# A change to a kernel

A Trainium2 kernel in raw Bass. Each change is traced through the code before it is run; then its result is given, and at the end why.

## The inputs

From the reference program:

~~~python
kernel_name = 'mk_adj_ffn_d2_adj_r2_7a9acd'
~~~

The reference program's inputs, by name, type and shape:

~~~text
x: float32 [64, 128, 128]
adj: float32 [64, 128, 128]
nodemask: float32 [64, 128]
L0_gnn_weight: float32 [128, 128]
L0_gnn_bias: float32 [128]
L0_ffn_router_w: float32 [8, 128]
L0_ffn_w1: float32 [8, 128, 128]
L0_ffn_b1: float32 [8, 128]
L0_ffn_w2: float32 [8, 128, 128]
L0_ffn_b2: float32 [8, 128]
L1_gnn_W: float32 [128, 128]
L1_gnn_b: float32 [128]
L1_gnn_a1: float32 [128]
L1_gnn_a2: float32 [128]
L1_gnn_att_b: float32 []
L1_ffn_Wr: float32 [128, 8]
L1_ffn_br: float32 [8]
L1_ffn_W1: float32 [8, 128, 256]
L1_ffn_b1: float32 [8, 256]
L1_ffn_W2: float32 [8, 256, 128]
L1_ffn_b2: float32 [8, 128]
L1_ffn_gamma: float32 [128]
L1_ffn_beta: float32 [128]
~~~

## The kernel

This version passes the check below. Parts that the changes do not touch are left out, as marked.

~~~python
import concourse.bass as bass
from concourse import mybir
from contextlib import ExitStack
fp32 = mybir.dt.float32
fp16 = mybir.dt.float16
int32 = mybir.dt.int32
ALU = mybir.AluOpType
ACT = mybir.ActivationFunctionType
AX = mybir.AxisListType
class Count:
    def __init__(self, sem, free=0):
        self.sem, self.free = sem, free
    def wait(self, eng, n):
        eng.wait_ge(self.sem, n + self.free)
class Chain:
    def __init__(self, eng, sem, base=0):
        self.eng, self.sem, self.base, self.n = eng, sem, base, 0
    def __call__(self, ins):
        self.n += 1
        ins.then_inc(self.sem, 1)
        self.eng.wait_ge(self.sem, self.base + self.n)
def graph_network(nc, x, adj, nodemask, g0_w, g0_b, f0_router, f0_w1, f0_b1, f0_w2, f0_b2,
                  g1_w, g1_b, g1_a1, g1_a2, g1_attb, f1_wr, f1_br, f1_w1, f1_b1, f1_w2, f1_b2,
                  gamma, beta, out):
    B, N, D = x.shape
    E = f0_router.shape[0]
    F = f1_w1.shape[2]
    HALVES = F // D
    T = 4
    GW = T * N
    G = B // T
    CAPACITY = float(-(-B * N * 5 // (4 * E)))
    EPS = 1e-5
    WS = 64.0
    BIG = -3.0e38
    ctx = ExitStack()
    with ctx:
        def sb(name, shape, dt=fp32):
            return ctx.enter_context(nc.sbuf_tensor(name, shape, dt))
        credits = []
        def count(name, free=0):
            c = Count(ctx.enter_context(nc.semaphore(name)), free)
            if free:
                credits.append(c)
            return c
        def sem(name):
            return ctx.enter_context(nc.semaphore(name))
        X = sb("X", [128, B * D])
# ... lines 49 to 52 left out
        XN = sb("XN", [128, 2, GW])
        ZT = sb("ZT", [128, 2, GW])
# ... lines 55 to 60 left out
        ident = sb("ident", [128, 128])
        ident16 = sb("ident16", [128, 128], fp16)
        ones = sb("ones", [128, 128])
        selector = sb("selector", [128, E, 128], fp16)
        rank = sb("rank", [128, E])
        two_ones = sb("two_ones", [128, 128], fp16)
        rows_in = sb("rows_in", [128, 128])
        cols = sb("cols", [128, 128])
        g0w = sb("g0w", [128, D])
        g0b = sb("g0b", [128, D])
        g1w = sb("g1w", [128, D])
        g1b = sb("g1b", [128, D])
        avec = sb("avec", [128, 4])
        attb = sb("attb", [128, 1])
        wr = sb("wr", [128, E])
        br = sb("br", [B, E])
        gam = sb("gam", [128, D])
        bet = sb("bet", [128, D])
        epst = sb("epst", [128, 1])
        router_h = sb("router_h", [128, E], fp16)
        router_l = sb("router_l", [128, E], fp16)
        raw = sb("raw", [128, 2 * E * D + 2 * E * F])
        w1raw = raw[:, 0:E * D]
        w2raw = raw[:, E * D:2 * E * D]
        m1raw = raw[:, 2 * E * D:2 * E * D + E * F]
        m2raw = raw[:, 2 * E * D + E * F:]
        w1h, w1l = sb("w1h", [128, E * D], fp16), sb("w1l", [128, E * D], fp16)
        w2h, w2l = sb("w2h", [128, E * D], fp16), sb("w2l", [128, E * D], fp16)
        m1h, m1l = sb("m1h", [128, E * F], fp16), sb("m1l", [128, E * F], fp16)
        b2raw = sb("b2raw", [128, D])
        b2w = sb("b2w", [128, D], fp16)
        b2t = sb("b2t", [128, D], fp16)
        mb1raw = XTl[:, :].bitcast(fp32)[0:64, E * D:E * D + E * F]
        mb1 = sb("mb1", [128, E * F], fp16)
        mb2 = sb("mb2", [E, D])
        mbt = XTh[0:64, 0:E * F]
        wTh, wTl = sb("wTh", [128, D], fp16), sb("wTl", [128, D], fp16)
        v12 = sb("v12", [128, 2])
        v1h, v1l = sb("v1h", [128, 128], fp16), sb("v1l", [128, 128], fp16)
        v2h, v2l = sb("v2h", [128, 128], fp16), sb("v2l", [128, 128], fp16)
        att_const = sb("att_const", [128, 1])
        lg = [ZT[:, 0, :], sb("gates", [128, B * E]), ZT[:, 1, :], adj_in[:, 3, :]]
        small = [sb(f"small{i}", [128, B]) for i in range(3)]
        cpad = sb("cpad", [128, 2, T, 128], fp16)
        cT = sb("cT", [128, 2, GW], fp16)
        h32 = adj_in
        hc32 = ZT
        hh = sb("hh", [128, 4, GW], fp16)
        hl = sb("hl", [128, 4, GW], fp16)
        def in_raw(k, n=2):
            return raw[:, k * GW:(k + n) * GW].rearrange("p (a c) -> p a c", a=n)
        sig, att, H = in_raw(0), in_raw(2), in_raw(4)
        U = in_raw(6)
        frac = sb("frac", [128, 2, 3 * T])
        xsum = sb("xsum", [128, B])
        r = [sb(f"r{i}", [B, E]) for i in range(6)]
        rc = [sb(f"rc{i}", [B, 1]) for i in range(8)]
        diag = sb("diag", [B, 4, B])
        gate = sb("gate", [128, 4, B])
        index = sb("index", [128, 2 * B], int32)
        mix = sb("mix", [B, 2, E])
        mixT = sb("mixT", [E, 2, B])
        b2sum = sb("b2sum", [128, D], fp16)
        b2high = sb("b2high", [128, D], fp16)
        pick = sb("pick", [128, B], fp16)
        hT = sb("hT", [128, 4, 2 * F])
        PS = ctx.enter_context(nc.psum_tensor("PS", [128, 8, 512], fp32))
        def bank(i):
            return PS[:, i, :]
        def tile(t, b, n=1, w=128):
            return t[:, bass.ds(b * w, n * w)]
        vec = sem("vec_own")
        scl = sem("act_own")
        pool = sem("pool_own")
        weights_loaded = sem("weights_loaded")
        big_loaded = sem("big_loaded")
        mid_high = sem("mid_high")
        late_high = sem("late_high")
        late_low = sem("late_low")
        ident_made = sem("ident_made")
        prep_pe = sem("prep_pe")
        prep_hi = sem("prep_hi")
# ... lines 143 to 165 left out
        logits_made = sem("logits_made")
# ... lines 167 to 194 left out
        n4_act = count("n4_act")
        n4_dve = count("n4_dve")
        n4_turned = count("n4_turned", 2)
        n4_kept = count("n4_kept", 2)
        n4h_saved = count("n4h_saved")
        n4l_saved = count("n4l_saved", 2)
        route_pe = sem("route_pe")
        route_dve = sem("route_dve")
# ... lines 203 to 219 left out
        CG = 4
        CB = CG * T
        CHUNKS = B // CB
        block = ctx.enter_context(nc.Block())
        @block.sync
        def _(sp):
# ... lines 226 to 231 left out
            with sp.Fori(0, G // 4) as it:
                for q in range(4):
                    g = it * 4 + q
                    adj_turned.wait(sp, it * 4 + (q - 3))
                    sp.dma_start(adj_in[:, q, :].rearrange("p (t d) -> p t d", t=T),
                                 adj[bass.ds(g * T, T), :, :].rearrange("t p d -> p t d")).then_inc(group_loaded[q], 16)
            for dst, src in (
                    (w1raw.rearrange("p (e f) -> p e f", e=E), f0_w1.rearrange("e d f -> d e f")),
# ... lines 240 to 252 left out
        SMALL, BIG_LOADS = 16 * (15 + 1 + 3 + 2), 16 * 4
        @block.gpsimd
        def _(g_):
# ... lines 256 to 270 left out
            def add_row(g, row):
                return g_.tensor_tensor(tile(X, g, 1, GW).rearrange("p (t d) -> p t d", t=T),
                                        tile(X, g, 1, GW).rearrange("p (t d) -> p t d", t=T),
                                        row[:, :].unsqueeze(1).broadcast_to([128, T, D]), ALU.add)
# ... lines 275 to 281 left out
            with g_.Fori(0, G // 2) as it:
                for p in range(2):
                    g = it * 2 + p
                    n2_act.wait(g_, g + 1)
                    n2_dve.wait(g_, g + 1)
                    g_.tensor_tensor(tile(X, g, 1, GW), tile(X, g, 1, GW), XN[:, p, :], ALU.add).then_inc(n2_added.sem, 1)
            with g_.Fori(0, G * E // 8) as it:
                for k in range(8):
# ... lines 290 to 294 left out
            def attend(g, p):
                sig_ready.wait(g_, g + 1)
                att_used.wait(g_, g - 1)
                g_.tensor_tensor(att[:, p, :], sig[:, p, :], tile(adjT, g, 1, GW), ALU.mult).then_inc(att_ready.sem, 1)
            def residual(g, p):
                u_saved.wait(g_, g + 1)
                g_.tensor_tensor(tile(X, g, 1, GW), U[:, p, :], tile(X, g, 1, GW), ALU.add).then_inc(x3_ready.sem, 1)
            g_.wait_ge(adj_masked, G)
            attend(0, 0)
# ... lines 304 to 310 left out
            with g_.Fori(0, G // 2) as it:
                for p in range(2):
                    g = it * 2 + p
                    n4_act.wait(g_, g + 1)
                    n4_dve.wait(g_, g + 1)
                    add_row(g, bet).then_inc(xb_ready.sem, 1)
            def fetch(g, p):
                n4l_saved.wait(g_, g + 1)
                f_made.wait(g_, (g - 1) * T)
                for dst, src in ((hh, XTh), (hl, XTl)):
                    ins = g_.tensor_copy(dst[:, p, :], tile(src, g, 1, GW))
                ins.then_inc(x_fetched.sem, 1)
# ... lines 323 to 326 left out
        def _(act):
            own = Chain(act, scl)
            def load(dst, src):
                act.dma_start(dst, src).then_inc(weights_loaded, 16)
# ... lines 331 to 350 left out
            def sqrt(k):
                act.wait_ge(moments, k)
                act.activation(ln_a[:, :], ln_c[:, :], ACT.Sqrt, bias=epst[:, :]).then_inc(sqrt_done, 1)
            def norm(dst, g, ready, rows=range(T)):
                for j in rows:
                    ins = act.activation(dst[:, j * D:(j + 1) * D], X[:, bass.ds(g * GW + j * D, D)], ACT.Identity,
                                         bias=nmr[:, bass.ds(g * T + j, 1)], scale=rstd[:, bass.ds(g * T + j, 1)])
                ins.then_inc(ready.sem, 1)
            act.wait_ge(weights_loaded, SMALL)
            act.wait_ge(ident_made, 1)
            own(act.activation(ident16[:, :], ident[:, :], ACT.Copy))
            act.wait_ge(prep_pe, 1)
            own(act.activation(cols[:, 0:B + 2 * E], bank(6)[:, 0:B + 2 * E], ACT.Copy))
            own(act.activation(wTh[:, :], bank(6)[:, 128:256], ACT.Copy, scale=WS))
            own(act.activation(v12[:, :], bank(6)[:, 256:258], ACT.Copy, scale=WS))
            own(act.activation(v1h[:, :], v12[:, 0:1].broadcast_to([128, 128]), ACT.Copy))
            own(act.activation(v2h[:, :], v12[:, 1:2].broadcast_to([128, 128]), ACT.Copy))
            own(act.activation(router_h[:, :], cols[:, B:B + E], ACT.Copy, scale=WS))
            own(act.activation(att_const[:, :], bank(6)[:, 258:259], ACT.Identity, bias=attb[:, :]))
            act.sem_inc(prep_hi, 1)
            sqrt(1)
            act.wait_ge(ln_ready, 1)
            def save_adj(g, q):
                adj_turned.wait(act, g + 1)
                act.activation(tile(adjT, g, 1, GW), bank(q % 2), ACT.Copy).then_inc(adjT_saved.sem, 1)
            def save_z(g, p):
                z_made.wait(act, g + 1)
                o_made.wait(act, g - 1)
                act.activation(ZT[:, p, :], bank(2 + p), ACT.Copy).then_inc(z_saved.sem, 1)
            def n1_norm(g, p):
                z_made.wait(act, g - 1)
                norm(XN[:, p, :], g, xn_act, (0, 1, 2))
            def g0_step(g, q):
                if not (isinstance(g, int) and g + 2 >= G):
                    n1_norm(g + 2, q % 2)
                    save_adj(g + 2, q + 2)
                if not (isinstance(g, int) and g + 1 >= G):
                    save_z(g + 1, (q + 1) % 2)
# ... lines 389 to 410 left out
            def n2_norm(g, p):
                n2_turned.wait(act, g - 1)
                n2_added.wait(act, g - 1)
                norm(XN[:, p, :], g, n2_act, (0, 1))
            def n2_high(g, p):
                n2_turned.wait(act, g + 1)
                act.activation(tile(XTh, g, 1, GW), bank(p), ACT.Copy).then_inc(n2h_saved.sem, 1)
            n2_norm(0, 0)
            with act.Fori(0, G // 2 - 1) as it:
# ... lines 420 to 427 left out
            def gelu(n, k):
                up_made.wait(act, n + 1)
                hc_ready.wait(act, n - 1)
                act.activation(h32[:, k % 2, :], bank(k % 2), ACT.Gelu, bias=cols[:, B + E + k % E:B + E + k % E + 1],
                               scale=1.0 / WS).then_inc(gelu_done.sem, 1)
            def high(n, k):
                hc_ready.wait(act, n + 1)
                down_made.wait(act, n - 3)
                act.activation(hh[:, k % 4, :], hc32[:, k % 2, :], ACT.Copy).then_inc(hh_ready.sem, 1)
            gelu(0, 0)
            for k in range(E):
# ... lines 439 to 452 left out
            def n3_norm(g, p):
                n3_turned.wait(act, g - 1)
                norm(XN[:, p, :], g, n3_ready)
            def n3_high(g, p):
                n3_turned.wait(act, g + 1)
                act.activation(hh[:, p, :], bank(0), ACT.Copy).then_inc(n3h_saved.sem, 1)
            def sigmoid(g, p):
                scores_made.wait(act, g + 1)
                att_ready.wait(act, g - 1)
                act.activation(sig[:, p, :], bank(1 + p), ACT.Sigmoid, bias=att_const[:, 0:1],
                               scale=1.0 / WS).then_inc(sig_ready.sem, 1)
            n3_norm(0, 0)
            n3_norm(1, 1)
# ... lines 466 to 474 left out
                    sigmoid(g + 1, 1 - p)
                    n3_norm(g + 4, p)
            n3_high(G - 2, 0)
            sigmoid(G - 3, 1)
            n3_high(G - 1, 1)
            sigmoid(G - 2, 0)
            sigmoid(G - 1, 1)
            sqrt(4)
            act.wait_ge(ln_ready, 4)
            def n4_norm(g, p):
                n4_turned.wait(act, g - 1)
                n4_kept.wait(act, g - 1)
                norm(XN[:, p, :], g, n4_act, (0, 1))
            def n4_high(g, p):
                n4_turned.wait(act, g + 1)
                act.activation(tile(XTh, g, 1, GW), bank(6 + p), ACT.Copy).then_inc(n4h_saved.sem, 1)
            n4_norm(0, 0)
            with act.Fori(0, G // 2 - 1) as it:
                for p in range(2):
                    n4_norm(it * 2 + (p + 1), 1 - p)
                    n4_high(it * 2 + p, p)
            n4_norm(G - 1, 1)
            n4_high(G - 2, 0)
            n4_high(G - 1, 1)
            act.wait_ge(route_dve, 2)
            act.activation(r[1][:, :], r[1][:, :], ACT.Exp).then_inc(route_act, 1)
            act.wait_ge(route_dve, 4)
            act.activation(r[1][:, :], r[1][:, :], ACT.Exp).then_inc(route_act, 1)
            act.wait_ge(route_dve, 5)
            act.activation(rc[5][:, :], rc[5][:, :], ACT.Exp).then_inc(route_act, 1)
            def gelu2(b, k):
                f_made.wait(act, b + 1)
                h_turned.wait(act, b - 3)
                act.activation(h32[:, k % 4, :], bank(k % 2), ACT.Gelu, scale=1.0 / WS).then_inc(g_ready.sem, 1)
            def gated(b, k):
                h_turned.wait(act, b + 1)
                y_made.wait(act, b - 3)
                act.activation(hT[:, k % 4, F:2 * F], bank(3 + k % 2 * 2)[:, 0:F], ACT.Copy,
                               scale=gate[:, 1, bass.ds(b, 1)]).then_inc(hT_act.sem, 1)
            def z_norm(b):
                z = tile(adjT, b)
                act.activation(z, z, ACT.Identity, bias=nmr[:, bass.ds(b, 1)],
                               scale=rstd[:, bass.ds(b, 1)]).then_inc(norm_ready.sem, 1)
            def z_root(c):
                act.wait_ge(z_moments, c + 1)
                at = bass.ds(c * CB, CB)
                act.activation(ln_a[:, at], ln_c[:, at], ACT.Sqrt, bias=epst[:, :]).then_inc(z_sqrt, 1)
            def chunk(c, first=False, last=False):
                for i in range(CG):
                    for k in range(T):
# ... lines 525 to 550 left out
        def _(dve):
            own = Chain(dve, vec)
            def low(dst, src, high_part):
                own(dve.scalar_tensor_tensor(dst, src, WS, high_part, ALU.mult, ALU.subtract))
            def finish_stats(k):
                me, qe, mo, qo = (stats[:, :, i] for i in (1, 2, 4, 5))
                own(dve.tensor_tensor(ln_b[:, :], me, mo, ALU.subtract))
                own(dve.tensor_tensor(ln_c[:, :], qe, qo, ALU.add))
                own(dve.scalar_tensor_tensor(ln_b[:, :], ln_b[:, :], 0.25, ln_b[:, :], ALU.mult, ALU.mult))
                own(dve.scalar_tensor_tensor(ln_c[:, :], ln_c[:, :], 1.0 / D, ln_b[:, :], ALU.mult, ALU.add))
                dve.sem_inc(moments, 1)
                own(dve.tensor_tensor(ln_b[:, :], me, mo, ALU.add))
                dve.wait_ge(sqrt_done, k)
                own(dve.reciprocal(rstd[:, :], ln_a[:, :]))
                own(dve.scalar_tensor_tensor(nmr[:, :], ln_b[:, :], -0.5, rstd[:, :], ALU.mult, ALU.mult))
                dve.sem_inc(ln_ready, 1)
            def group_stats(g, rows=range(T)):
                for j in rows:
                    ins = dve.bn_stats(stats[:, bass.ds(g * T + j, 1), :], tile(X, g * T + j))
                return ins
# ... lines 571 to 579 left out
            finish_stats(1)
            def norm(g, p, ready, rows=(2, 3)):
                for j in rows:
                    ins = dve.tensor_scalar(XN[:, p, j * D:(j + 1) * D], X[:, bass.ds(g * GW + j * D, D)],
                                            rstd[:, bass.ds(g * T + j, 1)], nmr[:, bass.ds(g * T + j, 1)],
                                            ALU.mult, ALU.add)
                ins.then_inc(ready.sem, 1)
            def n1_norm(g, p):
                z_made.wait(dve, g - 1)
                norm(g, p, xn_dve, (3,))
            def n1_add(g, p):
                o_made.wait(dve, g + 1)
                bias_added.wait(dve, g + 1)
                dve.tensor_tensor(tile(X, g, 1, GW), bank(4 + p), tile(X, g, 1, GW), ALU.add).then_inc(x1_saved.sem, 1)
            def n1_stats(g):
                x1_saved.wait(dve, g + 1)
                group_stats(g).then_inc(own_stats, 1)
            n1_norm(0, 0)
            n1_norm(1, 1)
            dve.wait_ge(prep_hi, 1)
            low(router_l[:, :], cols[:, B:B + E], router_h[:, :])
            low(wTl[:, :], bank(6)[:, 128:256], wTh[:, :])
            own(dve.tensor_tensor(v1l[:, :], v12[:, 0:1].broadcast_to([128, 128]), v1h[:, :], ALU.subtract))
            own(dve.tensor_tensor(v2l[:, :], v12[:, 1:2].broadcast_to([128, 128]), v2h[:, :], ALU.subtract))
            own(dve.tensor_copy(selector[:, :, :], ident[:, 0:E].unsqueeze(2).broadcast_to([128, E, 128])))
            own(dve.tensor_tensor(selector[:, :, :], selector[:, :, :],
                                  ident[:, 32:32 + E].unsqueeze(2).broadcast_to([128, E, 128]), ALU.add))
            own(dve.tensor_tensor(pick[:, :], ident[:, 0:B], ident[:, B:2 * B], ALU.add))
            own(dve.tensor_scalar(pick[:, :], pick[:, :], 1.0 / WS, None, ALU.mult))
            dve.sem_inc(prep_done, 1)
            n1_norm(2, 0)
            n1_add(0, 0)
            n1_norm(3, 1)
# ... lines 613 to 628 left out
            def n2_norm(g, p):
                n2_turned.wait(dve, g - 1)
                n2_added.wait(dve, g - 1)
                norm(g, p, n2_dve)
            def n2_low(g, p):
                n2h_saved.wait(dve, g + 1)
                dve.tensor_tensor(tile(XTl, g, 1, GW), bank(p), tile(XTh, g, 1, GW),
                                  ALU.subtract).then_inc(n2l_saved.sem, 1)
            n2_norm(0, 0)
            dve.wait_ge(mid_high, 1)
            low(w1l[:, :], w1raw, w1h[:, :])
            low(w2l[:, :], w2raw, w2h[:, :])
            low(b2w[64:64 + E, :], b2raw[64:64 + E, :], b2t[64:64 + E, :])
            dve.sem_inc(prep_done, 1)
            with dve.Fori(0, G // 2 - 1) as it:
                for p in range(2):
                    n2_norm(it * 2 + (p + 1), 1 - p)
                    n2_low(it * 2 + p, p)
            n2_norm(G - 1, 1)
            n2_low(G - 2, 0)
            n2_low(G - 1, 1)
            dve.wait_ge(logits_made, 1)
            def v3(t):
                return t.rearrange("p (b e) -> p b e", e=E)
            def wide(t):
                return t[:, :].unsqueeze(2).broadcast_to([128, B, E])
            L, O, K, M = lg[0], lg[1][:, :], lg[2], lg[3]
            m1, m2, kk = small
            rank3 = rank[:, :].unsqueeze(1).broadcast_to([128, B, E])
            own(dve.tensor_scalar(L, bank(7), 1.0 / WS, None, ALU.mult))
            own(dve.tensor_reduce(m1[:, :], v3(L), AX.X, ALU.max))
            own(dve.tensor_tensor(v3(M), v3(L), wide(m1), ALU.subtract))
            dve.sem_inc(exp_in, 1)
            own(dve.tensor_tensor(v3(K), v3(L), wide(m1), ALU.is_equal))
            own(dve.tensor_tensor(v3(K), v3(K), rank3, ALU.mult))
            own(dve.tensor_reduce(kk[:, :], v3(K), AX.X, ALU.max))
            own(dve.tensor_tensor(v3(O), v3(K), wide(kk), ALU.is_equal))
            own(dve.scalar_tensor_tensor(L, O, BIG, L, ALU.mult, ALU.add))
            own(dve.tensor_reduce(m2[:, :], v3(L), AX.X, ALU.max))
            own(dve.tensor_tensor(v3(K), v3(L), wide(m2), ALU.is_equal))
            own(dve.tensor_tensor(v3(K), v3(K), rank3, ALU.mult))
            own(dve.tensor_reduce(kk[:, :], v3(K), AX.X, ALU.max))
            own(dve.tensor_tensor(v3(K), v3(K), wide(kk), ALU.is_equal))
            own(dve.tensor_tensor(O, O, K, ALU.add))
            dve.wait_ge(exp_out, 1)
            own(dve.tensor_tensor(O, O, M, ALU.mult))
            own(dve.tensor_reduce(m1[:, :], v3(O), AX.X, ALU.add))
            own(dve.reciprocal(m1[:, :], m1[:, :]))
            own(dve.tensor_tensor(v3(O), v3(O), wide(m1), ALU.mult))
            def gates(g, p):
                c_turned.wait(dve, g - 1)
                src = O[:, bass.ds(g * T * E, T * E)].rearrange("p (t e) -> p t e", e=E)
                own_g(dve.tensor_scalar(cpad[:, p, :, 0:E], src, 1.0, None, ALU.mult))
                own_g(dve.tensor_scalar(cpad[:, p, :, 64:64 + E], src, 1.0, None, ALU.mult))
                dve.tensor_tensor(cpad[:, p, :, 32:32 + E], src, cpad[:, p, :, 0:E],
                                  ALU.subtract).then_inc(cpad_ready.sem, 1)
            def gates_copy(g, p):
                c_turned.wait(dve, g + 1)
                if not (isinstance(g, int) and g < 2):
                    down_made.wait(dve, g * E - E)
                dve.tensor_copy(cT[:, p, :], bank(6).bitcast(fp16)[:, 0:GW]).then_inc(c_saved.sem, 1)
            def gate_hidden(n, k):
                gelu_done.wait(dve, n + 1)
                cb_made.wait(dve, n + 1)
                hl_ready.wait(dve, n - 1)
                dve.tensor_tensor(hc32[:, k % 2, :], bank(2 + k % 2), h32[:, k % 2, :],
                                  ALU.mult).then_inc(hc_ready.sem, 1)
            def mask_adj(g):
                dve.tensor_tensor(tile(adjT, g, 1, GW).rearrange("p (t d) -> p t d", t=T),
                                  tile(adjT, g, 1, GW).rearrange("p (t d) -> p t d", t=T),
                                  cols[:, bass.ds(g * T, T)].unsqueeze(2).broadcast_to([128, T, D]),
                                  ALU.mult).then_inc(adj_masked, 1)
            def ffn_add(g, p):
                moe_made.wait(dve, g + 1)
                dve.scalar_tensor_tensor(tile(X, g, 1, GW), bank(4 + p), 1.0 / WS, tile(X, g, 1, GW),
                                         ALU.mult, ALU.add).then_inc(x2_saved.sem, 1)
            def ffn_stats(g, rows):
                x2_saved.wait(dve, g + 1)
                ins = group_stats(g, rows)
                if T - 1 in rows:
                    ins.then_inc(own_stats, 1)
            def extras(g, k, p):
                if k == 1:
                    mask_adj(g)
                elif k == 4:
                    ffn_add(g - 1, p)
                elif k in (5, 6):
                    ffn_stats(g - 1, range(k * 2 - 10, k * 2 - 8))
# ... lines 717 to 750 left out
            def n3_low(g, p):
                n3h_saved.wait(dve, g + 1)
                dve.tensor_tensor(hl[:, p, :], bank(0), hh[:, p, :], ALU.subtract).then_inc(n3l_saved.sem, 1)
            def project(g, p):
                proj_made.wait(dve, g + 1)
                att_used.wait(dve, g - 1)
                dve.scalar_tensor_tensor(H[:, p, :].rearrange("p (t d) -> p t d", t=T),
                                         bank(3 + p).rearrange("p (t d) -> p t d", t=T), 1.0 / WS,
                                         g1b[:, :].unsqueeze(1).broadcast_to([128, T, D]),
                                         ALU.mult, ALU.add).then_inc(h_saved.sem, 1)
            def attended(g, p, chain):
                att_used.wait(dve, g + 1)
# ... lines 763 to 774 left out
            def x3_stats(g):
                x3_ready.wait(dve, g + 1)
                group_stats(g).then_inc(own_stats, 1)
            LINKS3 = 5
            def g1_step(g, q, base):
                if 1 <= base <= G:
                    attended(g - 1, (q - 1) % 2, Chain(dve, frac_own, (g - 1) * LINKS3))
                if base + 2 < G:
                    n3_low(g + 2, q % 2)
                if base >= 2:
                    x3_stats(g - 2)
                if base + 1 < G:
                    project(g + 1, (q + 1) % 2)
# ... lines 788 to 791 left out
            g1_step(1, 1, 1)
            with dve.Fori(1, G // 2 - 1) as it:
                for p in range(2):
                    g1_step(it * 2 + p, p, 2)
            for g in range(G - 2, G + 2):
                g1_step(g, g % 2, g)
            done_stats += G
            dve.wait_ge(own_stats, done_stats)
            finish_stats(4)
            def n4_norm(g, p):
                n4_turned.wait(dve, g - 1)
                n4_kept.wait(dve, g - 1)
                norm(g, p, n4_dve)
            def n4_low(g, p):
                n4_act.wait(dve, g + 1)
                n4_dve.wait(dve, g + 1)
                dve.tensor_scalar(tile(adjT, g, 1, GW), XN[:, p, :], 1.0, None, ALU.mult).then_inc(n4_kept.sem, 1)
                n4h_saved.wait(dve, g + 1)
                dve.tensor_tensor(tile(XTl, g, 1, GW), bank(6 + p), tile(XTh, g, 1, GW),
                                  ALU.subtract).then_inc(n4l_saved.sem, 1)
            n4_norm(0, 0)
            with dve.Fori(0, G // 2 - 1) as it:
                for p in range(2):
                    n4_norm(it * 2 + (p + 1), 1 - p)
                    n4_low(it * 2 + p, p)
            n4_norm(G - 1, 1)
            n4_low(G - 2, 0)
            n4_low(G - 1, 1)
            dve.wait_ge(route_pe, 1)
            own(dve.tensor_copy(xsum[:, :], bank(5)[:, 0:B]))
            dve.sem_inc(route_dve, 1)
            dve.wait_ge(route_pe, 2)
            def row(t, n=E):
                return t[:, 0:1].broadcast_to([B, n])
            own(dve.scalar_tensor_tensor(r[0][:, :], bank(2)[0:B, 0:E], 1.0 / N, br[:, :], ALU.mult, ALU.add))
            own(dve.tensor_reduce(rc[0][:, :], r[0][:, :], AX.X, ALU.max))
            own(dve.tensor_tensor(r[1][:, :], r[0][:, :], row(rc[0]), ALU.subtract))
            dve.sem_inc(route_dve, 1)
            dve.wait_ge(route_act, 1)
            own(dve.tensor_reduce(rc[1][:, :], r[1][:, :], AX.X, ALU.add))
            own(dve.reciprocal(rc[1][:, :], rc[1][:, :]))
            own(dve.tensor_tensor(r[2][:, :], r[1][:, :], row(rc[1]), ALU.mult))
            dve.sem_inc(route_dve, 1)
            dve.wait_ge(route_pe, 3)
            own(dve.tensor_scalar(r[3][:, :], bank(3)[0:B, 0:E], float(N), CAPACITY, ALU.mult, ALU.max))
            own(dve.reciprocal(r[4][:, :], r[3][:, :]))
            own(dve.tensor_scalar(r[4][:, :], r[4][:, :], CAPACITY, None, ALU.mult))
            own(dve.tensor_scalar(r[3][:, :], r[3][:, :], CAPACITY, None, ALU.is_gt))
            own(dve.tensor_scalar(r[4][:, :], r[4][:, :], -1.0, None, ALU.add))
            own(dve.tensor_tensor(r[4][:, :], r[4][:, :], r[3][:, :], ALU.mult))
            own(dve.tensor_scalar(r[4][:, :], r[4][:, :], 1.0, None, ALU.add))
            own(dve.tensor_tensor(r[0][:, :], r[2][:, :], r[4][:, :], ALU.mult))
            own(dve.tensor_reduce(rc[0][:, :], r[0][:, :], AX.X, ALU.max))
            own(dve.tensor_tensor(r[1][:, :], r[0][:, :], row(rc[0]), ALU.subtract))
            dve.sem_inc(route_dve, 1)
            dve.wait_ge(route_act, 2)
            own(dve.tensor_reduce(rc[1][:, :], r[1][:, :], AX.X, ALU.add))
            own(dve.reciprocal(rc[1][:, :], rc[1][:, :]))
            own(dve.tensor_tensor(r[0][:, :], r[1][:, :], row(rc[1]), ALU.mult))
            for i, (m, k) in enumerate(((rc[0], rc[2]), (rc[1], rc[3]))):
                own(dve.tensor_reduce(m[:, :], r[0][:, :], AX.X, ALU.max))
                own(dve.tensor_tensor(r[2][:, :], r[0][:, :], row(m), ALU.is_equal))
                own(dve.tensor_tensor(r[2][:, :], r[2][:, :], rank[0:B, :], ALU.mult))
                own(dve.tensor_reduce(k[:, :], r[2][:, :], AX.X, ALU.max))
                if i == 0:
                    own(dve.tensor_tensor(r[2][:, :], r[2][:, :], row(k), ALU.is_equal))
                    own(dve.scalar_tensor_tensor(r[0][:, :], r[2][:, :], BIG, r[0][:, :], ALU.mult, ALU.add))
            own(dve.tensor_tensor(rc[5][:, :], rc[1][:, :], rc[0][:, :], ALU.subtract))
            dve.sem_inc(route_dve, 1)
            dve.wait_ge(route_act, 3)
            own(dve.tensor_scalar(rc[6][:, :], rc[5][:, :], 1.0, None, ALU.add))
            own(dve.reciprocal(rc[6][:, :], rc[6][:, :]))
            own(dve.tensor_tensor(rc[7][:, :], rc[5][:, :], rc[6][:, :], ALU.mult))
            for i, (c, w) in enumerate(((rc[2], rc[6]), (rc[3], rc[7]))):
                own(dve.tensor_scalar(mix[:, i, :], rank[0:B, :], c[:, 0:1], w[:, 0:1], ALU.is_equal, ALU.mult))
            own(dve.tensor_tensor(mix[:, 0, :], mix[:, 0, :], mix[:, 1, :], ALU.add))
            for c in (rc[2], rc[3]):
                own(dve.tensor_scalar(c[:, :], c[:, :], -float(F), float(E * F), ALU.mult, ALU.add))
            for i, c in enumerate((rc[6], rc[7], rc[2], rc[3])):
                own(dve.tensor_scalar(diag[:, i, :], ident[0:B, 0:B], c[:, 0:1], None, ALU.mult))
            dve.sem_inc(route_dve, 1)
            dve.wait_ge(route_pe, 4)
            own(dve.tensor_copy(gate[:, :, :], bank(2)[:, 0:4 * B].rearrange("p (i b) -> p i b", i=4)))
            own(dve.tensor_copy(index[:, :].rearrange("p (b k) -> p k b", k=2), gate[:, 2:4, :]))
            dve.sem_inc(route_ready, 1)
            own(dve.tensor_copy(mixT[:, :, :], bank(6)[0:E, 0:B].unsqueeze(1).broadcast_to([E, 2, B])))
            dve.sem_inc(route_dve, 1)
            dve.wait_ge(route_pe, 5)
            own(dve.tensor_scalar(b2high[:, :], bank(7)[:, 0:D], WS, None, ALU.mult))
            own(dve.tensor_copy(b2sum[0:B, :], b2high[0:B, :]))
            low(b2sum[B:2 * B, :], bank(7)[B:2 * B, 0:D], b2high[B:2 * B, :])
            dve.sem_inc(route_ready, 1)
            z_own = sem("z_own")
            out_own = sem("out_own")
            chunk_own = sem("chunk_own")
            def gated(b, k):
                h_turned.wait(dve, b + 1)
                y_made.wait(dve, b - 3)
                dve.tensor_scalar(hT[:, k % 4, 0:F], bank(2 + k % 2 * 2)[:, 0:F], gate[:, 0, bass.ds(b, 1)], None,
                                  ALU.mult).then_inc(hT_dve.sem, 1)
            def z_sum(b, k):
                y_made.wait(dve, b + 1)
                dve.tensor_tensor(tile(adjT, b), bank(6 + k % 2)[:, 0:D], tile(adjT, b), ALU.add).then_inc(y_saved.sem, 1)
            def z_stats(b):
                y_saved.wait(dve, b + 1)
                dve.bn_stats(stats[:, bass.ds(b, 1), :], tile(adjT, b)).then_inc(z_own, 1)
            def z_begin(c, link):
                at = bass.ds(c * CB, CB)
                me, qe, mo, qo = (stats[:, at, i] for i in (1, 2, 4, 5))
                dve.wait_ge(z_own, c * CB + CB)
                link(dve.tensor_tensor(ln_b[:, at], me, mo, ALU.subtract))
                link(dve.tensor_tensor(ln_c[:, at], qe, qo, ALU.add))
                link(dve.scalar_tensor_tensor(ln_b[:, at], ln_b[:, at], 0.25, ln_b[:, at], ALU.mult, ALU.mult))
                link(dve.scalar_tensor_tensor(ln_c[:, at], ln_c[:, at], 1.0 / D, ln_b[:, at], ALU.mult, ALU.add))
                dve.sem_inc(z_moments, 1)
                link(dve.tensor_tensor(ln_b[:, at], me, mo, ALU.add))
            def z_end(c, link):
                at = bass.ds(c * CB, CB)
                dve.wait_ge(z_sqrt, c + 1)
                link(dve.reciprocal(rstd[:, at], ln_a[:, at]))
                link(dve.scalar_tensor_tensor(nmr[:, at], ln_b[:, at], -0.5, rstd[:, at], ALU.mult, ALU.mult))
                dve.sem_inc(z_ln, 1)
            def finish_group(g):
                norm_ready.wait(dve, g * T + T)
                dve.tensor_tensor(tile(adjT, g, 1, GW).rearrange("p (t d) -> p t d", t=T),
                                  tile(adjT, g, 1, GW).rearrange("p (t d) -> p t d", t=T),
                                  gam[:, :].unsqueeze(1).broadcast_to([128, T, D]), ALU.mult).then_inc(out_own, 1)
                xb_ready.wait(dve, g + 1)
                dve.wait_ge(out_own, g + 1)
                dve.tensor_tensor(tile(X, g, 1, GW), tile(adjT, g, 1, GW), tile(X, g, 1, GW),
                                  ALU.add).then_inc(out_ready.sem, 1)
            LINKS = 7
            def chunk(c, first=False, last=False):
                for i in range(CG):
                    for k in range(T):
# ... lines 927 to 950 left out
        def _(pe):
            def product(dst, parts, **kw):
                for i, (a, c) in enumerate(parts):
                    ins = pe.matmul(dst, a, c, start=(i == 0), stop=(i == len(parts) - 1))
                return ins
            def turn_adj(g, loads, q):
                pe.wait_ge(group_loaded[q], loads * 16)
                adjT_saved.wait(pe, g - 1)
                for j in range(T):
                    ins = pe.transpose(bank(q % 2)[:, j * N:(j + 1) * N], adj_in[:, q, j * N:(j + 1) * N], ident[:, :])
                ins.then_inc(adj_turned.sem, 1)
            def prepare():
                pe.wait_ge(weights_loaded, SMALL)
                pe.wait_ge(ident_made, 1)
                pe.transpose(bank(6)[:, 0:B + 2 * E], rows_in[0:B + 2 * E, :], ident[0:B + 2 * E, 0:B + 2 * E])
                pe.transpose(bank(6)[:, 128:256], g1w[:, :], ident[:, :])
                pe.matmul(bank(6)[:, 256:258], g1w[:, :], avec[:, 0:2], start=True, stop=True)
                b_wide = avec[:, 2:3].broadcast_to([128, 128])
                pe.matmul(bank(6)[:, 258:259], b_wide, avec[:, 0:1], start=True, stop=False)
                pe.matmul(bank(6)[:, 258:259], b_wide, avec[:, 1:2], start=False, stop=True).then_inc(prep_pe, 1)
            def g0_z(g, p):
                xn_act.wait(pe, g + 1)
                xn_dve.wait(pe, g + 1)
                adjT_saved.wait(pe, g + 1)
                z_saved.wait(pe, g - 1)
                for j in range(T):
                    ins = pe.matmul(bank(2 + p)[:, j * N:(j + 1) * N], XN[:, p, j * D:(j + 1) * D],
                                    adjT[:, bass.ds(g * GW + j * N, N)], start=True, stop=True)
                ins.then_inc(z_made.sem, 1)
            def g0_out(g, p):
                z_saved.wait(pe, g + 1)
                x1_saved.wait(pe, g - 1)
                for j in range(T):
                    ins = pe.matmul(bank(4 + p)[:, j * D:(j + 1) * D], ZT[:, p, j * N:(j + 1) * N], g0w[:, :],
                                    start=True, stop=True)
                ins.then_inc(o_made.sem, 1)
            def g0_step(g, it, q):
                if q < 2 or not isinstance(g, int):
                    turn_adj(g + 2, it + (1 if q < 2 else 2), (q + 2) % 4)
                g0_out(g, q % 2)
                if not (isinstance(g, int) and g + 1 >= G):
                    g0_z(g + 1, (q + 1) % 2)
# ... lines 993 to 997 left out
                for q in range(4):
                    g0_step(it * 4 + q, it, q)
            for q in range(4):
                g0_step(G - 4 + q, G // 4 - 1, q)
            pe.wait_ge(prep_done, 1)
            def n2_turn(g, p):
                n2_act.wait(pe, g + 1)
                n2_dve.wait(pe, g + 1)
                n2l_saved.wait(pe, g - 1)
                for j in range(T):
                    ins = pe.transpose(bank(p)[:, j * N:(j + 1) * N], XN[:, p, j * D:(j + 1) * D], ident[:, :])
                ins.then_inc(n2_turned.sem, 1)
            def route(g, p):
                n2l_saved.wait(pe, g + 1)
                for j in range(T):
                    xh, xl = (tile(t, g * T + j) for t in (XTh, XTl))
                    ins = product(bank(7)[:, bass.ds(g * T * E + j * E, E)],
                                  [(xh, router_h[:, :]), (xh, router_l[:, :]), (xl, router_h[:, :])])
                return ins
            n2_turn(0, 0)
            n2_turn(1, 1)
            with pe.Fori(0, G // 2 - 1) as it:
                for p in range(2):
                    n2_turn(it * 2 + (p + 2), p)
                    route(it * 2 + p, p)
            route(G - 2, 0)
            route(G - 1, 1).then_inc(logits_made, 1)
            pe.wait_ge(prep_done, 2)
            def turn_gates(g, p):
                cpad_ready.wait(pe, g + 1)
                if not (isinstance(g, int) and g < 1):
                    c_saved.wait(pe, g)
                for j in range(T):
                    ins = pe.transpose(bank(6).bitcast(fp16)[:, j * N:(j + 1) * N], cpad[:, p, j, :], ident16[:, :])
                ins.then_inc(c_turned.sem, 1)
            def up(g, k):
                n = g * E + k
                gelu_done.wait(pe, n - 1)
                e = k % E
                w = slice(e * D, (e + 1) * D)
                xh, xl = (tile(t, g, 1, GW) for t in (XTh, XTl))
                product(bank(k % 2), [(w1h[:, w], xh), (w1l[:, w], xh), (w1h[:, w], xl)]).then_inc(up_made.sem, 1)
            def spread(g, k, p):
                n = g * E + k
                hc_ready.wait(pe, n - 1)
                if k == 0:
                    c_saved.wait(pe, g + 1)
                pe.matmul(bank(2 + k % 2), selector[:, k, :], cT[:, p, :], start=True, stop=True).then_inc(cb_made.sem, 1)
            def down(g, k, p):
                n = g * E + k
# ... lines 1048 to 1064 left out
            LAG = 3
            def first_step(g, k, p, last=False):
                up(g, k)
                spread(g, k, p)
                if k == 1 and not last:
                    turn_gates(g + 1, 1 - p)
# ... lines 1071 to 1093 left out
            def n3_turn(g, p):
                n3_ready.wait(pe, g + 1)
                if not (isinstance(g, int) and g < 1):
                    n3l_saved.wait(pe, g)
                for j in range(T):
                    ins = pe.transpose(bank(0)[:, j * N:(j + 1) * N], XN[:, p, j * D:(j + 1) * D], ident[:, :])
                ins.then_inc(n3_turned.sem, 1)
# ... lines 1101 to 1145 left out
            g1_project(G - 1, 1)
            g1_attend(G - 2, 0)
            g1_attend(G - 1, 1)
            sums_read.wait(pe, G)
            u_saved.wait(pe, G)
            with pe.Fori(0, G // 2) as it:
                for p in range(2):
                    g = it * 2 + p
                    n4_act.wait(pe, g + 1)
                    n4_dve.wait(pe, g + 1)
                    n4l_saved.wait(pe, g - 1)
                    for j in range(T):
                        pe.matmul(bank(5)[:, bass.ds(g * T + j, 1)], XN[:, p, j * D:(j + 1) * D], ones[:, 0:1],
                                  start=True, stop=True)
                    for j in range(T):
                        ins = pe.transpose(bank(6 + p)[:, j * N:(j + 1) * N], XN[:, p, j * D:(j + 1) * D], ident[:, :])
                    ins.then_inc(n4_turned.sem, 1)
            n4_turned.wait(pe, G)
            pe.sem_inc(route_pe, 1)
            pe.wait_ge(route_dve, 1)
            pe.matmul(bank(2)[0:B, 0:E], xsum[:, :], wr[:, :], start=True, stop=True).then_inc(route_pe, 1)
            pe.wait_ge(route_dve, 3)
            pe.matmul(bank(3)[0:B, 0:E], ones[0:B, 0:B], r[2][:, :], start=True, stop=True).then_inc(route_pe, 1)
            pe.wait_ge(route_dve, 6)
            pe.matmul(bank(2)[:, 0:4 * B], ones[0:B, :], diag[:, :, :].rearrange("p i b -> p (i b)"),
                      start=True, stop=True)
            n4l_saved.wait(pe, G)
            pe.transpose(bank(6)[0:E, 0:B], mix[:, 0, :], ident[0:B, 0:B]).then_inc(route_pe, 1)
            pe.wait_ge(route_dve, 7)
            pe.matmul(bank(7)[:, 0:D], mixT[:, :, :].rearrange("e k b -> e (k b)"), mb2[:, :],
                      start=True, stop=True).then_inc(route_pe, 1)
            pe.wait_ge(route_ready, 1)
            pe.wait_ge(late_low, 1)
            AHEAD = 2
            def experts(b, n):
                _, v = nc.values_load_multi_w_load_instructions(
                    index[0:1, bass.ds(b * 2, 2 * n)], engines=(mybir.EngineType.PE,), min_val=0, max_val=(E - 1) * F,
                    skip_runtime_bounds_check_because="the index of an expert's first column")
                return [(v[2 * i], v[2 * i + 1]) for i in range(n)]
            def ffn_up(b, k, es):
                g_ready.wait(pe, b - 1)
                s = slice(k % T * N, (k % T + 1) * N)
                xh, xl = hh[:, k // T % 2, s], hl[:, k // T % 2, s]
                for i, e in enumerate(es):
                    at = bass.ds(e, F)
                    ins = product(bank(k % 2)[:, i * F:(i + 1) * F], [(xh, m1h[:, at]), (xh, m1l[:, at]), (xl, m1h[:, at]),
                                                                      (two_ones[:, :], mb1[:, at])])
                ins.then_inc(f_made.sem, 1)
            def ffn_turn(b, k):
                g_ready.wait(pe, b + 1)
                hT_act.wait(pe, b - 1)
                hT_dve.wait(pe, b - 1)
                for i in range(2 * HALVES):
                    ins = pe.transpose(bank(2 + k % 2 * 2 + i // HALVES)[:, i % HALVES * N:(i % HALVES + 1) * N],
                                       h32[:, k % 4, i * N:(i + 1) * N], ident[:, :])
                ins.then_inc(h_turned.sem, 1)
            def ffn_down(b, k, es):
                hT_act.wait(pe, b + 1)
                hT_dve.wait(pe, b + 1)
                y_saved.wait(pe, b - 1)
                parts = [(hT[:, k % 4, (i * HALVES + h) * N:(i * HALVES + h + 1) * N], m2raw[:, bass.ds(e + h * D, D)])
                         for i, e in enumerate(es) for h in range(HALVES)]
                parts.append((pick[:, bass.ds(b, 1)].broadcast_to([128, N]), b2sum[:, :]))
                product(bank(6 + k % 2)[:, 0:D], parts).then_inc(y_made.sem, 1)
            first = experts(0, AHEAD)
            x_fetched.wait(pe, 1)
# ... lines 1212 to 1214 left out
            pe.wait_ge(route_ready, 2)
            def group_round(it, q, last=False):
                es = experts(it * (2 * T) + q * T, T if last else T + AHEAD)
                for k in range(T):
                    if not (last and k >= T - AHEAD):
                        if k == T - AHEAD:
                            x_fetched.wait(pe, it * 2 + (q + 2))
                        ffn_up(it * (2 * T) + (q * T + k + AHEAD), q * T + k + AHEAD, es[k + AHEAD])
                    if not (last and k == T - 1):
                        ffn_turn(it * (2 * T) + (q * T + k + 1), k + 1)
                    ffn_down(it * (2 * T) + (q * T + k), k, es[k])
# ... lines 1226 to 1230 left out
_INS = ['x', 'adj', 'nodemask', 'L0_gnn_weight', 'L0_gnn_bias', 'L0_ffn_router_w', 'L0_ffn_w1', 'L0_ffn_b1',
        'L0_ffn_w2', 'L0_ffn_b2', 'L1_gnn_W', 'L1_gnn_b', 'L1_gnn_a1', 'L1_gnn_a2', 'L1_gnn_att_b', 'L1_ffn_Wr',
        'L1_ffn_br', 'L1_ffn_W1', 'L1_ffn_b1', 'L1_ffn_W2', 'L1_ffn_b2', 'L1_ffn_gamma', 'L1_ffn_beta']
def kernel(**inputs):
# ... lines 1235 to 1240 left out
    for name in _INS:
# ... lines 1242 to 1245 left out
        args.append(nc.dram_tensor(f"in_{name}", a.shape, _mybir.dt.from_np(a.dtype), kind="ExternalInput").ap())
    shape = arrays["in_x"].shape
    args.append(nc.dram_tensor("out_dram", shape, _mybir.dt.float32, kind="ExternalOutput").ap())
# ... lines 1249 to 1252 left out
~~~

## The check

Each version is built for the chip and then run in the instruction-level simulator with its race detector on. The run must end, and the outputs must be finite and agree with the reference within bounds. A version can fail by a data race, a semaphore race, a deadlock, NaN or inf, wrong values, a read of memory that it has not written, or a refusal by the build. The simulator fills memory that was never written with NaN and refuses most reads of bytes that still belong to an earlier tile.

## Change 1, to the kernel above

~~~diff
--- before.py
+++ after.py
@@ -77,8 +77,7 @@
         gam = sb("gam", [128, D])
         bet = sb("bet", [128, D])
         epst = sb("epst", [128, 1])
-        router_h = sb("router_h", [128, E], fp16)
-        router_l = sb("router_l", [128, E], fp16)
+        router = sb("router", [128, 2 * E], fp16)
         raw = sb("raw", [128, 2 * E * D + 2 * E * F])
         w1raw = raw[:, 0:E * D]
         w2raw = raw[:, E * D:2 * E * D]
@@ -127,6 +126,7 @@
         PS = ctx.enter_context(nc.psum_tensor("PS", [128, 8, 512], fp32))
         def bank(i):
             return PS[:, i, :]
+        logits = PS[:, 6:8, :].rearrange("p a c -> p (a c)")
         def tile(t, b, n=1, w=128):
             return t[:, bass.ds(b * w, n * w)]
         vec = sem("vec_own")
@@ -365,7 +365,7 @@
             own(act.activation(v12[:, :], bank(6)[:, 256:258], ACT.Copy, scale=WS))
             own(act.activation(v1h[:, :], v12[:, 0:1].broadcast_to([128, 128]), ACT.Copy))
             own(act.activation(v2h[:, :], v12[:, 1:2].broadcast_to([128, 128]), ACT.Copy))
-            own(act.activation(router_h[:, :], cols[:, B:B + E], ACT.Copy, scale=WS))
+            own(act.activation(router[:, 0:E], cols[:, B:B + E], ACT.Copy, scale=WS))
             own(act.activation(att_const[:, :], bank(6)[:, 258:259], ACT.Identity, bias=attb[:, :]))
             act.sem_inc(prep_hi, 1)
             sqrt(1)
@@ -484,7 +484,7 @@
             def n4_norm(g, p):
                 n4_turned.wait(act, g - 1)
                 n4_kept.wait(act, g - 1)
-                norm(XN[:, p, :], g, n4_act, (0, 1))
+                norm(XN[:, p, :], g, n4_act, (0, 1, 2))
             def n4_high(g, p):
                 n4_turned.wait(act, g + 1)
                 act.activation(tile(XTh, g, 1, GW), bank(6 + p), ACT.Copy).then_inc(n4h_saved.sem, 1)
@@ -597,7 +597,7 @@
             n1_norm(0, 0)
             n1_norm(1, 1)
             dve.wait_ge(prep_hi, 1)
-            low(router_l[:, :], cols[:, B:B + E], router_h[:, :])
+            low(router[:, E:2 * E], cols[:, B:B + E], router[:, 0:E])
             low(wTl[:, :], bank(6)[:, 128:256], wTh[:, :])
             own(dve.tensor_tensor(v1l[:, :], v12[:, 0:1].broadcast_to([128, 128]), v1h[:, :], ALU.subtract))
             own(dve.tensor_tensor(v2l[:, :], v12[:, 1:2].broadcast_to([128, 128]), v2h[:, :], ALU.subtract))
@@ -655,7 +655,9 @@
             L, O, K, M = lg[0], lg[1][:, :], lg[2], lg[3]
             m1, m2, kk = small
             rank3 = rank[:, :].unsqueeze(1).broadcast_to([128, B, E])
-            own(dve.tensor_scalar(L, bank(7), 1.0 / WS, None, ALU.mult))
+            halves = logits.rearrange("p (b i e) -> p b i e", i=2, e=E)
+            own(dve.tensor_scalar(v3(L), halves[:, :, 0, :], 1.0 / WS, None, ALU.mult))
+            own(dve.scalar_tensor_tensor(v3(L), halves[:, :, 1, :], 1.0 / WS, v3(L), ALU.mult, ALU.add))
             own(dve.tensor_reduce(m1[:, :], v3(L), AX.X, ALU.max))
             own(dve.tensor_tensor(v3(M), v3(L), wide(m1), ALU.subtract))
             dve.sem_inc(exp_in, 1)
@@ -801,12 +803,14 @@
             def n4_norm(g, p):
                 n4_turned.wait(dve, g - 1)
                 n4_kept.wait(dve, g - 1)
-                norm(g, p, n4_dve)
+                norm(g, p, n4_dve, (3,))
             def n4_low(g, p):
                 n4_act.wait(dve, g + 1)
                 n4_dve.wait(dve, g + 1)
                 dve.tensor_scalar(tile(adjT, g, 1, GW), XN[:, p, :], 1.0, None, ALU.mult).then_inc(n4_kept.sem, 1)
                 n4h_saved.wait(dve, g + 1)
+                dve.tensor_reduce(xsum[:, bass.ds(g * T, T)], bank(6 + p).rearrange("p (t n) -> p t n", t=T),
+                                  AX.X, ALU.add)
                 dve.tensor_tensor(tile(XTl, g, 1, GW), bank(6 + p), tile(XTh, g, 1, GW),
                                   ALU.subtract).then_inc(n4l_saved.sem, 1)
             n4_norm(0, 0)
@@ -817,10 +821,8 @@
             n4_norm(G - 1, 1)
             n4_low(G - 2, 0)
             n4_low(G - 1, 1)
+            dve.sem_inc(route_dve, 1)
             dve.wait_ge(route_pe, 1)
-            own(dve.tensor_copy(xsum[:, :], bank(5)[:, 0:B]))
-            dve.sem_inc(route_dve, 1)
-            dve.wait_ge(route_pe, 2)
             def row(t, n=E):
                 return t[:, 0:1].broadcast_to([B, n])
             own(dve.scalar_tensor_tensor(r[0][:, :], bank(2)[0:B, 0:E], 1.0 / N, br[:, :], ALU.mult, ALU.add))
@@ -832,7 +834,7 @@
             own(dve.reciprocal(rc[1][:, :], rc[1][:, :]))
             own(dve.tensor_tensor(r[2][:, :], r[1][:, :], row(rc[1]), ALU.mult))
             dve.sem_inc(route_dve, 1)
-            dve.wait_ge(route_pe, 3)
+            dve.wait_ge(route_pe, 2)
             own(dve.tensor_scalar(r[3][:, :], bank(3)[0:B, 0:E], float(N), CAPACITY, ALU.mult, ALU.max))
             own(dve.reciprocal(r[4][:, :], r[3][:, :]))
             own(dve.tensor_scalar(r[4][:, :], r[4][:, :], CAPACITY, None, ALU.mult))
@@ -870,13 +872,13 @@
             for i, c in enumerate((rc[6], rc[7], rc[2], rc[3])):
                 own(dve.tensor_scalar(diag[:, i, :], ident[0:B, 0:B], c[:, 0:1], None, ALU.mult))
             dve.sem_inc(route_dve, 1)
-            dve.wait_ge(route_pe, 4)
+            dve.wait_ge(route_pe, 3)
             own(dve.tensor_copy(gate[:, :, :], bank(2)[:, 0:4 * B].rearrange("p (i b) -> p i b", i=4)))
             own(dve.tensor_copy(index[:, :].rearrange("p (b k) -> p k b", k=2), gate[:, 2:4, :]))
             dve.sem_inc(route_ready, 1)
             own(dve.tensor_copy(mixT[:, :, :], bank(6)[0:E, 0:B].unsqueeze(1).broadcast_to([E, 2, B])))
             dve.sem_inc(route_dve, 1)
-            dve.wait_ge(route_pe, 5)
+            dve.wait_ge(route_pe, 4)
             own(dve.tensor_scalar(b2high[:, :], bank(7)[:, 0:D], WS, None, ALU.mult))
             own(dve.tensor_copy(b2sum[0:B, :], b2high[0:B, :]))
             low(b2sum[B:2 * B, :], bank(7)[B:2 * B, 0:D], b2high[B:2 * B, :])
@@ -1007,21 +1009,23 @@
                 for j in range(T):
                     ins = pe.transpose(bank(p)[:, j * N:(j + 1) * N], XN[:, p, j * D:(j + 1) * D], ident[:, :])
                 ins.then_inc(n2_turned.sem, 1)
-            def route(g, p):
+            def route(g):
                 n2l_saved.wait(pe, g + 1)
                 for j in range(T):
                     xh, xl = (tile(t, g * T + j) for t in (XTh, XTl))
-                    ins = product(bank(7)[:, bass.ds(g * T * E + j * E, E)],
-                                  [(xh, router_h[:, :]), (xh, router_l[:, :]), (xl, router_h[:, :])])
+                    pe.matmul(logits[:, bass.ds((g * T + j) * 2 * E, 2 * E)], xh, router[:, :],
+                              start=True, stop=False, skip_group_check=True)
+                    ins = pe.matmul(logits[:, bass.ds((g * T + j) * 2 * E, E)], xl, router[:, 0:E],
+                                    start=False, stop=True, skip_group_check=True)
                 return ins
             n2_turn(0, 0)
             n2_turn(1, 1)
             with pe.Fori(0, G // 2 - 1) as it:
                 for p in range(2):
                     n2_turn(it * 2 + (p + 2), p)
-                    route(it * 2 + p, p)
-            route(G - 2, 0)
-            route(G - 1, 1).then_inc(logits_made, 1)
+                    route(it * 2 + p)
+            route(G - 2)
+            route(G - 1).then_inc(logits_made, 1)
             pe.wait_ge(prep_done, 2)
             def turn_gates(g, p):
                 cpad_ready.wait(pe, g + 1)
@@ -1155,13 +1159,8 @@
                     n4_dve.wait(pe, g + 1)
                     n4l_saved.wait(pe, g - 1)
                     for j in range(T):
-                        pe.matmul(bank(5)[:, bass.ds(g * T + j, 1)], XN[:, p, j * D:(j + 1) * D], ones[:, 0:1],
-                                  start=True, stop=True)
-                    for j in range(T):
                         ins = pe.transpose(bank(6 + p)[:, j * N:(j + 1) * N], XN[:, p, j * D:(j + 1) * D], ident[:, :])
                     ins.then_inc(n4_turned.sem, 1)
-            n4_turned.wait(pe, G)
-            pe.sem_inc(route_pe, 1)
             pe.wait_ge(route_dve, 1)
             pe.matmul(bank(2)[0:B, 0:E], xsum[:, :], wr[:, :], start=True, stop=True).then_inc(route_pe, 1)
             pe.wait_ge(route_dve, 3)
~~~

### Trace

1. The hunks, in order.
 - `router_h`/`router_l` become one `router` of [128, 2E] fp16.
 - `logits` is a view of PSUM banks 6 and 7 flattened to 1024 columns.
 - ACT writes `router[:, 0:E]`; DVE writes `router[:, E:2 * E]`.
 - The n4 norm rows move to ACT (0, 1, 2) and DVE (3,).
 - `L` is built from two reads of `logits`.
 - `n4_low` gains a `tensor_reduce` from `bank(6 + p)` into `xsum`.
 - The DVE copy of bank 5 into `xsum` goes; `dve.sem_inc(route_dve, 1)` moves ahead of the `route_pe` wait, and the later `route_pe` waits drop by one.
 - `route` uses two matmuls per tile into `logits`, with `skip_group_check`.
 - PE loses the sums into bank 5, `n4_turned.wait(pe, G)` and `pe.sem_inc(route_pe, 1)`.

2. Shapes. `bank(7)` held B*E logits in 512 columns and `v3(L)` spans GW = T*N = 512, so B*E = 512. With N = 128 and T = 4, taking E = 8 gives B = 64 and G = 16. Tile b now starts at column 16b, the last at 63*16 = 1008, ending at 1024. Since 512/16 = 32, no 16-column output crosses a bank. The view is contiguous per partition and keeps partitions in dim 0.

3. Router writers. ACT writes columns 0:8 through `own`, then `act.sem_inc(prep_hi, 1)`. DVE waits `prep_hi`, then `low(...)` fills 8:16 through `own`, and `prep_done` follows. PE has `pe.wait_ge(prep_done, 1)` before `route`. Both halves are written before the first matmul.

4. Does bank 6 still hold preparation data when `route` starts? ACT's copies of bank 6 are all chained before `prep_hi`, and the DVE read for `wTl` is chained before `prep_done`. The first route matmul comes after `prep_done`, so those readers are finished. The n2 transposes use banks 0 and 1.

5. Is accumulation in `route` right? For tile 0, the first matmul has `start=True` on columns 0:16, clears the bank's bits in all quadrants written, and writes hi*hi and hi*lo. The second adds lo*hi to columns 0:8, whose bits were just set. Tile 1 starts on 16:32 and clears bits again, but tile 0 is finished and clearing leaves data. The Trainium skill (PSUM) says that bits, not bytes, are cleared. Tile 32 opens bank 7; tile 63 ends it. The three products match the old sum.

6. Reading it. `halves[:, :, 0, :]` and `halves[:, :, 1, :]` are [128, 64, 8] with step 16. The second instruction has one PSUM tensor and one SBUF tensor, a legal pair. Both go through `own`, after `logits_made`, whose increment rides on the last matmul. Bank 6 is next written by `turn_gates` after `cpad_ready`, which DVE issues after these chained reads. Bank 6 is therefore free by then.

7. n4 rows. ACT takes rows 0, 1, 2 and DVE row 3, together four. Each still signals once per group, and PE waits on both `n4_act` and `n4_dve`. The slot guards `n4_turned` and `n4_kept` are unchanged.

8. The new reduction's source. Transposed `bank(6 + p)` holds [d, t*128 + n], so reducing n gives column g*4 + t of sums over nodes, the same values as the ones product. For g = 0 the columns are 0:4; for g = 15 they are 60:64. `n4h_saved.wait(dve, g + 1)` precedes it, so PE has finished and ACT has read the bank. PE reuses the bank for g + 2 after `n4l_saved` counts g + 1, an increment on the subtraction behind the reduction in DVE's strict FIFO. The PSUM side is guarded.

9. `route_pe` count. PE now raises it by the logits matmul (1), the bank 3 sum (2), the transpose of `mix` (3) and the bank 7 product (4). DVE waits 1, 2, 3, 4. `route_dve` still rises before each use: 1 for `xsum`, 2 for the first exp, 3 for `r[2]`, 4, 5, 6 and 7. No wait lacks an increment.

10. Who orders the `xsum` writes before PE's read? The tail of DVE is `n4_low(G - 1, 1)` and then directly `dve.sem_inc(route_dve, 1)`. The last two instructions of `n4_low` are the `tensor_reduce`, with no increment, and the subtraction, incrementing `n4l_saved`. Nothing waits on DVE for `n4l_saved` before the `sem_inc`. Before the change `own(dve.tensor_copy(xsum...))` waited for its own completion, so the bare increment followed finished data.

11. Can the bare increment stand as a completion signal? The Trainium skill (PSUM, engine vs sequencer instructions) says semaphore operations run on the sequencer, which waits only for earlier instructions to be dispatched, so an increment not attached to the producing instruction may fire while it runs. Each other printed use of `sem_inc` is preceded by a wait, either through `own` or as in the removed `n4_turned.wait(pe, G)`.

12. Does another PE wait cover it? The n4 loop's last `n4l_saved.wait(pe, g - 1)` is at g = 15. With the two credits it needs 14 real increments, covering groups 0 to 13. `pe.wait_ge(route_dve, 1)` then admits the matmul reading `xsum[:, :]`, all 64 columns. `n4l_saved.wait(pe, G)` comes only later, before the transpose of `mix`. DVE's last wait, `n4h_saved` reaching 16, concerns ACT and precedes the reduction of group 15. Columns 60:64 have no ordering against PE's read, and 56:60 have only DVE's queue order, with no signal reaching PE.

13. Other effects of the removed PE wait: the matmul writes bank 2, whose earlier users are behind `sums_read` and `u_saved`, and the bank 6 transpose still waits `n4l_saved` for G. Both hold.

14. Weighing. Routing counts, banks and shapes hold. The one fault is the missing order on `xsum`: DVE's last two `tensor_reduce` instructions against PE's router matmul, present on every schedule as a missing ordering. The race detector is expected to report it before any wrong value is compared.

Verdict before the run: it fails with a data race (chance of passing: 8 in 100).

### Result

The version read memory that it had not written, or went out of bounds.

~~~text
RuntimeError: Attempt to read data for sbuf tensor xsum (id: 68) accessed memory that's partially uninitialized
~~~

## Trying a fix

Steps 10 to 12 found this: `xsum`, named in the message as partially uninitialized, is read before the last `tensor_reduce` lands. `dve.sem_inc(route_dve, 1)` needs a completion wait before it; `n4l_saved` at G supplies one without touching PE. Other printed bare increments already follow waits.

~~~diff
--- before.py
+++ after.py
@@ -822,4 +822,5 @@
             n4_low(G - 2, 0)
             n4_low(G - 1, 1)
+            n4l_saved.wait(dve, G)
             dve.sem_inc(route_dve, 1)
             dve.wait_ge(route_pe, 1)
~~~

The wait includes the two credits and asks for all G subtractions. Each follows its group's reduction in DVE's queue, so `route_dve` rises only after all of `xsum` is written. All those increments are issued before the wait, and none depends on `route_dve`, so no deadlock arises. The remaining risk is that the detector wants the reduction's own increment, but `group_stats` already signals only on its last instruction. A later fault could still show. Chance of passing: 90 in 100.

The patched version passed the check.

The pass confirms that waiting for the last subtraction before `route_dve` rises removes the early read; the patched version was not run on a chip. This cures the fault and keeps the whole change. PE's router matmul now also waits for the last subtraction, a little more than the reductions need. Moving PE's later `n4l_saved.wait(pe, G)` ahead of that matmul would also order it, but no run tested that.

## Why change 1 failed

The deciding rule is on the Trainium skill's PSUM page: a semaphore operation on the sequencer waits only until earlier engine instructions are dispatched. Before the change, `own(dve.tensor_copy(xsum[:, :], bank(5)[:, 0:B]))` waited for its own completion. The repair relies on VectorE finishing its queue in order, an inference. On a chip (not run) the same rule lets PE read stale bytes and give wrong router sums.

The trace in hindsight. Step 14 had the right fault but chose the wrong symptom: "The race detector is expected to report it before any wrong value is compared." It did not ask what the unordered bytes held.

The printed code answers that. `xsum = sb("xsum", [128, B])` has its own bytes, change 1 deletes the copy that filled it, and each reduction writes T columns once. An early read can therefore meet columns that nobody has written, which the check treats as a failure in itself. Both symptoms were open.

Step 2's E = 8, B = 64, G = 16 satisfy B*E = 512 and agree with the printed input shapes; steps 8 and 12 carry them into columns 56:64. The gap is the last two groups whatever G is. Step 11's list of waits, "either through `own` or as in the removed `n4_turned.wait(pe, G)`", leaves out `z_moments` and `z_ln`. Their increments follow `link(...)`, which left-out lines pass in, so the printed code does not show that wait, and the fix's remark on the other bare increments rests on it too. The waits counted in step 9 and the credit arithmetic in step 12 hold.

To carry over. Where a bare `sem_inc` announces engine writes, as it does here after the chained copy is replaced, check what waits for those writes to complete before the increment. If the buffer has no earlier writer, expect that the early read may show as an uninitialized read rather than as a race.
